# A change to a kernel

A Trainium2 kernel in raw Bass. Each change is traced through the code before it is run; then its result is given, and at the end why.

## The inputs

The reference program's inputs, by name, type and shape:

~~~text
r_dense_features: float32 [2048, 128]
ids: int32 [2048, 26]
tbl_0: float32 [1000, 128]
tbl_1: float32 [1250, 128]
tbl_2: float32 [1250, 128]
tbl_3: float32 [1250, 128]
tbl_4: float32 [1000, 128]
tbl_5: float32 [1250, 128]
tbl_6: float32 [12500, 128]
tbl_7: float32 [125000, 128]
tbl_8: float32 [1000, 128]
tbl_9: float32 [12500, 128]
tbl_10: float32 [1000, 128]
tbl_11: float32 [1250, 128]
tbl_12: float32 [1000, 128]
tbl_13: float32 [1250, 128]
tbl_14: float32 [1250, 128]
tbl_15: float32 [1250, 128]
tbl_16: float32 [1000, 128]
tbl_17: float32 [1000, 128]
tbl_18: float32 [12500, 128]
tbl_19: float32 [12500, 128]
tbl_20: float32 [1250, 128]
tbl_21: float32 [1000, 128]
tbl_22: float32 [1000, 128]
tbl_23: float32 [12500, 128]
tbl_24: float32 [1000, 128]
tbl_25: float32 [12500, 128]
W_top1: float32 [607, 512]
b_top1: float32 [512]
W_top2: float32 [512, 256]
b_top2: float32 [256]
W_top3: float32 [256, 1]
~~~

## The kernel

This version passes the check below.

~~~python
from contextlib import ExitStack
import numpy as np
import concourse.bass as bass
from concourse import mybir
P = 128
BATCH = 2048
D = 128
FIELDS = 26
FEATURES = FIELDS + 1
TILE = 256
TILES = BATCH // TILE
SUBS = TILE // P
H1, H2 = 512, 256
ONE_HOT = [0, 4, 8, 10, 12, 16, 17]
GATHERED = [f for f in range(FIELDS) if f not in ONE_HOT]
OH = len(ONE_HOT)
OH_ROWS = 1000
CHUNKS = 8
OH_P = OH_ROWS // CHUNKS
HALF = CHUNKS // 2
GATHERS = len(GATHERED)
WEIGHT_LOADS = 9
GROUP = 4
GROUPS = -(-GATHERS // GROUP)
FIRST_GROUP = GATHERS - (GROUPS - 1) * GROUP
TURN_SLOTS = 4
AHEAD = 2
BANK = 512
FPAD = 32
QUAD = 4
COLS = FEATURES - 1
QUADS = P // QUAD
PER = 8
GRAMS = QUADS // PER
ORDER = [0] + [1 + f for f in ONE_HOT] + [1 + f for f in GATHERED]
PAIRS = FEATURES * COLS // 2
STRIPS = [(i, 4, i + 4, FEATURES - i - 4) for i in range(0, FEATURES - 4, 4)]
CORNERS = [(i, min(3, FEATURES - 1 - i), i + 1, min(3, FEATURES - 1 - i)) for i in range(0, FEATURES - 1, 4)]
RECTS = [[STRIPS[0], STRIPS[4], CORNERS[6]], [STRIPS[1], STRIPS[3]], [STRIPS[2], STRIPS[5]] + CORNERS[:6]]
PAIR_CHUNKS = len(RECTS)
CHUNK_ROWS = [sum(n * m for _, n, _, m in rects) for rects in RECTS]
assert max(CHUNK_ROWS) <= P
def pair_start(i):
    return i * COLS - i * (i - 1) // 2
def lay_out_w1(w):
    chunks = []
    for rects in RECTS:
        chunk, at = np.zeros((P, w.shape[1]), w.dtype), 0
        for i0, n, j0, m in rects:
            for i in range(i0, i0 + n):
                for j in range(j0, j0 + m):
                    if i < j:
                        a, b = sorted((ORDER[i], ORDER[j]))
                        chunk[at] = w[D + pair_start(a) + b - a - 1]
                    at += 1
        chunks.append(chunk)
    return np.stack(chunks + [w[:D], w[D + PAIRS:]])
MOVES = sum(len(rects) for rects in RECTS)
F32 = mybir.dt.float32
F32R = mybir.dt.float32r
F16 = mybir.dt.float16
I32 = mybir.dt.int32
ALU = mybir.AluOpType
ACT = mybir.ActivationFunctionType
L1_BLOCKS = H1 // P
L2_BLOCKS = H2 // P
MLP_USES = L1_BLOCKS + L2_BLOCKS + 1
def build(nc, x_t, ids_gather, ids_one_hot, tables, w1, b1, w2, b2, w3, out):
    with ExitStack() as ctx:
        def sb(name, shape, dt=F32):
            return ctx.enter_context(nc.sbuf_tensor(name, shape, dt))
        def psum(name, shape):
            return ctx.enter_context(nc.psum_tensor(name, shape, F32))
        def sem(name):
            return ctx.enter_context(nc.semaphore(name))
        ident = sb("ident", [P, P])
        select = sb("select", [P, OH, P], F16)
        row_i = sb("row_i", [P, CHUNKS], I32)
        row_f = sb("row_f", [P, CHUNKS])
        table_parts = sb("table_parts", [P, 2, OH, CHUNKS, D], F32R)
        idx = [sb(f"idx{s}", [P, GATHERS], I32) for s in range(SUBS)]
        oh_ids_h = sb("oh_ids_h", [P, BATCH], F16)
        one_hot = sb("one_hot", [P, 2, CHUNKS, TILE], F32R)
        x_sb = sb("x_sb", [P, BATCH])
        rows = sb("rows", [P, SUBS, GATHERS, D])
        ET = sb("ET", [P, SUBS, QUADS, QUAD, FPAD])
        gram = sb("gram", [P, COLS, TILE])
        z = sb("z", [P, PAIR_CHUNKS, TILE])
        w1_sb = sb("w1_sb", [P, PAIR_CHUNKS + 1, H1])
        w2_sb = sb("w2_sb", [P, L1_BLOCKS, H2])
        w3_sb = sb("w3_sb", [P, L2_BLOCKS])
        b1_sb = sb("b1_sb", [P, L1_BLOCKS])
        b2_sb = sb("b2_sb", [P, L2_BLOCKS])
        h1 = sb("h1", [P, L1_BLOCKS, TILE])
        h2 = sb("h2", [P, L2_BLOCKS, TILE])
        y = sb("y", [1, BATCH])
        table_f32 = ET[:, :, :, :, :].rearrange("p s q r f -> p (s q r f)")[:, 0:OH * CHUNKS * D]
        oh_ids = gram[0:OH, 0:BATCH // TILE, :].rearrange("t j b -> t (j b)").bitcast(I32)
        w1_again = h1[:, 0:H1 // TILE, :].rearrange("p j b -> p (j b)")
        table_f32 = table_f32.rearrange("p (t c d) -> p t c d", t=OH, c=CHUNKS)
        ps_blocks = psum("ps_blocks", [P, TURN_SLOTS * GROUP, P])
        ps_turn = ps_blocks[:, :, :].rearrange("p (slot k) b -> p slot k b", k=GROUP)
        ps_gram = ps_blocks[:, :, :].rearrange("p (slot q) c -> p slot q c", q=PER)
        ps_ids = psum("ps_ids", [P, 2, BANK])
        ps_acc = psum("ps_acc", [P, 2, BANK])
        idx_in = [sem(f"idx_in{s}") for s in range(SUBS)]
        oh_ids_in = sem("oh_ids_in")
        x_in = sem("x_in")
        rows_in = [[sem(f"rows_in{s}_{g}") for g in range(GROUPS)] for s in range(SUBS)]
        w_in = sem("w_in")
        table_in = [sem(f"table_in{t}") for t in range(OH)]
        zeroed = sem("zeroed")
        consts = sem("consts")
        row_f_done = sem("row_f_done")
        ids_zero = sem("ids_zero")
        ids_cast = sem("ids_cast")
        part_hi = sem("part_hi")
        part_lo = sem("part_lo")
        pad_zero = sem("pad_zero")
        w1_summed = sem("w1_summed")
        ids_spread = sem("ids_spread")
        one_hot_done = sem("one_hot_done")
        half_done = sem("half_done")
        look_out = sem("look_out")
        turned = [sem(f"turned{s}") for s in range(SUBS)]
        turn_out = sem("turn_out")
        x_out = sem("x_out")
        gram_done = sem("gram_done")
        gram_out_dve = sem("gram_out_dve")
        gram_out_act = sem("gram_out_act")
        z_in = sem("z_in")
        z_last_in = sem("z_last_in")
        acc_done = sem("acc_done")
        acc_out = sem("acc_out")
        z_read = sem("z_read")
        y_out = sem("y_out")
        def static(i, *tiles):
            return isinstance(i, int) and i in tiles
        def group(g):
            return (FIRST_GROUP, 0) if g == 0 else (GROUP, FIRST_GROUP + (g - 1) * GROUP)
        def gram_block(s, g, r):
            at = s * P + r * QUADS + g * PER
            return (gram[0:COLS, :, at:at + PER],
                    ps_gram[r * FPAD:r * FPAD + COLS, g % 2, :, r * COLS:(r + 1) * COLS].rearrange("i q j -> i j q"))
        def moves(first, count):
            pairs = []
            for c, rects in enumerate(RECTS):
                p = 0
                for i0, n, j0, m in rects:
                    pairs.append((z[p:p + n * m, c, first:first + count],
                                  gram[i0:i0 + n, j0 - 1:j0 - 1 + m, first:first + count]))
                    p += n * m
            return pairs
        def columns(j):
            if not isinstance(j, int) or j < TILES - 1:
                return j * TILE, 0, TILE
            s = j - (TILES - 1)
            return (TILES - 1) * TILE + s * P, s * P, P
        def acc_slot(n):
            return (n + OH) % 2
        def by_sample(features):
            return features.rearrange("d s q r -> d s r q")
        def in_samples(source):
            return source.rearrange("d (s r q) -> d s r q", s=SUBS, r=QUAD)
        block = ctx.enter_context(nc.Block())
        @block.sync
        def _(sp):
            def load_idx(first, s):
                sp.dma_start(idx[s][:, :], ids_gather[bass.ds(first, P), :]).then_inc(idx_in[s], 16)
            def next_idx(i, s):
                first = sp.snap((i + 1) * TILE + s * P)
                sp.wait_ge(turned[s], GROUPS * (i + 1))
                load_idx(first, s)
            def move_pairs(i):
                copies = sp.snap(2 * SUBS * GRAMS * (i + 1))
                sp.wait_ge(gram_out_act, copies)
                sp.wait_ge(gram_out_dve, copies)
                if not static(i, 0):
                    sp.wait_ge(z_read, i)
                for to, source in moves(0, TILE):
                    sp.dma_start(to, source).then_inc(z_in, 16)
            def move_last_pairs():
                sp.wait_ge(z_read, TILES - 1)
                for s in range(SUBS):
                    copies = 2 * GRAMS * (SUBS * (TILES - 1) + s + 1)
                    sp.wait_ge(gram_out_act, copies)
                    sp.wait_ge(gram_out_dve, copies)
                    if s == 0:
                        for to, source in moves(0, P):
                            sp.dma_start(to, source).then_inc(z_in, 16)
                    else:
                        for to, source in moves(P, P)[0::2]:
                            sp.dma_start(to, source).then_inc(z_last_in, 16)
            for s in range(SUBS):
                load_idx(s * P, s)
            sp.dma_start(oh_ids[:, :], ids_one_hot).then_inc(oh_ids_in, 16)
            for t in range(OH):
                sp.dma_start(table_f32[0:OH_P, t, :, :], tables[ONE_HOT[t]].rearrange(
                    "(p c) d -> p c d", c=CHUNKS)).then_inc(table_in[t], 16)
            sp.dma_start(x_sb[:, :], x_t).then_inc(x_in, 16)
            for c in range(PAIR_CHUNKS + 1):
                sp.dma_start(w1_sb[:, c, :], w1[c, :, :]).then_inc(w_in, 16)
            sp.dma_start(w1_again, w1[PAIR_CHUNKS + 1, :, :]).then_inc(w_in, 16)
            sp.dma_start(w2_sb[:, :, :], w2.rearrange("(c p) n -> p c n", p=P)).then_inc(w_in, 16)
            sp.dma_start(w3_sb[:, :], w3).then_inc(w_in, 16)
            sp.dma_start(b1_sb[:, :], b1).then_inc(w_in, 16)
            sp.dma_start(b2_sb[:, :], b2).then_inc(w_in, 16)
            def tile(i):
                for s in range(SUBS):
                    next_idx(i, s)
                move_pairs(i)
            tile(0)
            with sp.Fori(1, TILES - 1) as i:
                tile(i)
            move_last_pairs()
        @block.gpsimd
        def _(pool):
            pool.memset(ident[:, :], 0.0).then_inc(zeroed, 1)
            pool.memset(select[:, :, :], 0.0).then_inc(zeroed, 1)
            pool.iota(row_i[:, :], pattern=[[1, CHUNKS]], base=0, channel_multiplier=CHUNKS).then_inc(consts, 1)
            pool.wait_ge(zeroed, 2)
            pool.affine_select(out=ident[:, :], in_=ident[:, :], compare_op=ALU.not_equal, fill=1.0, base=0,
                               pattern=[[-1, P]], channel_multiplier=1).then_inc(consts, 1)
            pool.affine_select(out=select[:, :, :], in_=select[:, :, :], compare_op=ALU.not_equal, fill=1.0,
                               base=0, pattern=[[-1, OH], [0, P]], channel_multiplier=1).then_inc(consts, 1)
            def gather(s):
                for n, f in enumerate(GATHERED):
                    pool.indirect_dma_start(
                        out=rows[:, s, n, :], out_offset=None, in_=tables[f],
                        in_offset=bass.IndirectOffsetOnAxis(ap=idx[s][:, n:n + 1], axis=0),
                    ).then_inc(rows_in[s][(n + GROUP - FIRST_GROUP) // GROUP], 16)
            for s in range(SUBS):
                pool.wait_ge(idx_in[s], 16)
                gather(s)
            landed = [pool.alloc_register(f"landed{s}") for s in range(SUBS)]
            for s in range(SUBS):
                pool.reg_mov(landed[s], 32)
            with pool.Fori(1, TILES) as i:
                for s in range(SUBS):
                    count = pool.snap(landed[s])
                    pool.wait_ge(turned[s], GROUPS * i)
                    pool.wait_ge(idx_in[s], count)
                    pool.reg_add(landed[s], landed[s], 16)
                    gather(s)
        @block.vector
        def _(dve):
            dve.memset(oh_ids_h[:, :], 0.0).then_inc(ids_zero, 1)
            dve.wait_ge(consts, 3)
            dve.tensor_copy(row_f[:, :], row_i[:, :]).then_inc(row_f_done, 1)
            dve.wait_ge(oh_ids_in, 16)
            dve.wait_ge(ids_zero, 1)
            dve.tensor_copy(oh_ids_h[0:OH, :], oh_ids[:, :]).then_inc(ids_cast, 1)
            dve.wait_ge(row_f_done, 1)
            def low_part(t):
                dve.wait_ge(part_hi, t + 1)
                dve.tensor_tensor(table_parts[0:OH_P, 1, t, :, :], table_f32[0:OH_P, t, :, :],
                                  table_parts[0:OH_P, 0, t, :, :], ALU.subtract).then_inc(part_lo, 1)
            def one_hots(i, ts):
                for t in ts:
                    dve.wait_ge(ids_spread, OH * i + t + 1)
                    for h in range(2):
                        if t >= 2:
                            dve.wait_ge(half_done, 2 * (OH * i + t - 2) + h + 1)
                        elif not static(i, 0) and t == 0 and h == 0:
                            dve.wait_ge(half_done, 2 * OH * i)
                        dve.tensor_tensor(
                            one_hot[0:OH_P, t % 2, h * HALF:(h + 1) * HALF, :],
                            ps_ids[0:OH_P, t % 2, 0:TILE].unsqueeze(1).to_broadcast([OH_P, HALF, TILE]),
                            row_f[0:OH_P, h * HALF:(h + 1) * HALF].unsqueeze(2).to_broadcast([OH_P, HALF, TILE]),
                            ALU.is_equal).then_inc(one_hot_done, 1)
            def gram_out(i, s):
                if s == 0 and not static(i, 0):
                    dve.wait_ge(z_in, 16 * MOVES * i)
                for g in range(GRAMS):
                    dve.wait_ge(gram_done, GRAMS * (SUBS * i + s) + g + 1)
                    for r in (0, 1):
                        dve.tensor_copy(*gram_block(s, g, r)).then_inc(gram_out_dve, 1)
            def tile(i, more=True):
                one_hots(i, range(AHEAD, OH))
                if static(i, 0):
                    dve.memset(ET[:, :, :, :, FEATURES:FPAD], 0.0).then_inc(pad_zero, 1)
                gram_out(i, 0)
                if more:
                    one_hots(i + 1, range(AHEAD))
                gram_out(i, 1)
                if static(i, 0):
                    dve.wait_ge(w_in, 16 * WEIGHT_LOADS)
                    dve.tensor_tensor(w1_sb[:, PAIR_CHUNKS, :], w1_sb[:, PAIR_CHUNKS, :], w1_again,
                                      ALU.add).then_inc(w1_summed, 1)
            for t in range(OH):
                if t < AHEAD:
                    one_hots(0, [t])
                low_part(t)
            dve.wait_ge(part_lo, OH)
            tile(0)
            with dve.Fori(1, TILES - 1) as i:
                tile(i)
            tile(TILES - 1, more=False)
        @block.scalar
        def _(act):
            for t in range(OH):
                act.wait_ge(table_in[t], 16)
                act.activation(table_parts[0:OH_P, 0, t, :, :], table_f32[0:OH_P, t, :, :], ACT.Copy).then_inc(part_hi, 1)
            act.wait_ge(x_in, 16)
            act.wait_ge(part_lo, OH)
            def dense_out(i):
                if not static(i, 0):
                    act.wait_ge(gram_done, SUBS * GRAMS * i)
                act.activation(by_sample(ET[:, :, :, :, 0]), in_samples(x_sb[:, bass.ds(i * TILE, TILE)]),
                               ACT.Copy).then_inc(x_out, 1)
            def looked_up_out(i, t):
                act.wait_ge(half_done, 2 * (OH * i + t + 1))
                act.activation(by_sample(ET[:, :, :, :, 1 + t]), in_samples(ps_acc[:, t % 2, 0:TILE]),
                               ACT.Copy).then_inc(look_out, 1)
            def turned_out(i, s, g):
                act.wait_ge(turned[s], GROUPS * i + g + 1)
                k, f = group(g)
                f += 1 + OH
                act.activation(ET[:, s, :, :, f:f + k].rearrange("d q r f -> d f r q"),
                               ps_turn[:, g % TURN_SLOTS, 0:k, :].rearrange("d f (r q) -> d f r q", q=QUADS),
                               ACT.Copy).then_inc(turn_out, 1)
            def gram_out(i, s, g):
                if s == 0 and g == 0 and not static(i, 0):
                    act.wait_ge(z_in, 16 * MOVES * i)
                act.wait_ge(gram_done, GRAMS * (SUBS * i + s) + g + 1)
                for r in (2, 3):
                    act.activation(*gram_block(s, g, r), ACT.Copy).then_inc(gram_out_act, 1)
            def relu(j, n, out, bias):
                act.wait_ge(acc_done, MLP_USES * j + n + 1)
                act.activation(out, ps_acc[:, acc_slot(n), 0:columns(j)[2]], ACT.Relu, bias=bias).then_inc(acc_out, 1)
            def layer_1_out(j, ms):
                for m in ms:
                    relu(j, m, h1[:, m, 0:columns(j)[2]], b1_sb[:, m:m + 1])
            def layer_2_out(j):
                for m in range(L2_BLOCKS):
                    relu(j, L1_BLOCKS + m, h2[:, m, 0:columns(j)[2]], b2_sb[:, m:m + 1])
            def layer_3_out(j):
                first, _, count = columns(j)
                act.wait_ge(acc_done, MLP_USES * (j + 1))
                act.activation(y[:, bass.ds(first, count)], ps_acc[0:1, acc_slot(MLP_USES - 1), 0:count],
                               ACT.Copy).then_inc(acc_out, 1)
            def tile(i, last=False):
                dense_out(i)
                for t in range(OH):
                    looked_up_out(i, t)
                    if 0 <= t - 1 < GROUPS:
                        turned_out(i, 0, t - 1)
                if static(i, 1):
                    act.wait_ge(w1_summed, 1)
                if not static(i, 0):
                    layer_1_out(i - 1, [0])
                for g in range(GRAMS):
                    gram_out(i, 0, g)
                if not static(i, 0):
                    layer_1_out(i - 1, range(1, L1_BLOCKS))
                for g in range(GROUPS):
                    turned_out(i, 1, g)
                if not static(i, 0) and not last:
                    layer_2_out(i - 1)
                for g in range(GRAMS):
                    if g == GRAMS - 1 and not static(i, 0) and not last:
                        layer_3_out(i - 1)
                    gram_out(i, 1, g)
            tile(0)
            act.wait_ge(w_in, 16 * WEIGHT_LOADS)
            with act.Fori(1, TILES - 1) as i:
                tile(i)
            tile(TILES - 1, last=True)
            act.wait_ge(gram_out_act, 2 * SUBS * GRAMS * TILES)
            act.wait_ge(gram_out_dve, 2 * SUBS * GRAMS * TILES)
            for to, source in moves(P, P)[1::2]:
                act.dma_start(to, source).then_inc(z_last_in, 16)
            layer_2_out(TILES - 2)
            layer_3_out(TILES - 2)
            for j in (TILES - 1, TILES):
                layer_1_out(j, range(L1_BLOCKS))
                layer_2_out(j)
                layer_3_out(j)
            act.wait_ge(acc_out, MLP_USES * (TILES + 1))
            act.dma_start(out.rearrange("b o -> o b"), y[:, :]).then_inc(y_out, 16)
            act.wait_ge(y_out, 16)
        @block.tensor
        def _(pe):
            def spread_ids(i, t):
                pe.matmul(ps_ids[0:OH_P, t % 2, 0:TILE], select[:, t, 0:OH_P], oh_ids_h[:, bass.ds(i * TILE, TILE)],
                          start=True, stop=True).then_inc(ids_spread, 1)
            def spread_ahead(i):
                if not static(i, 0):
                    pe.wait_ge(one_hot_done, 2 * OH * i)
                for t in range(2):
                    spread_ids(i, t)
            def look_up(i, t):
                if t >= 2:
                    pe.wait_ge(look_out, OH * i + t - 1)
                elif t == 0 and static(i, 1):
                    pe.wait_ge(look_out, OH)
                elif t == 0 and not static(i, 0):
                    pe.wait_ge(acc_out, MLP_USES * (i - 1))
                if static(i, 0):
                    pe.wait_ge(part_lo, t + 1)
                for h in range(2):
                    pe.wait_ge(one_hot_done, 2 * (OH * i + t) + h + 1)
                    for c in range(HALF):
                        for part in range(2):
                            last = pe.matmul(ps_acc[:, t % 2, 0:TILE], table_parts[0:OH_P, part, t, h * HALF + c, :],
                                             one_hot[0:OH_P, t % 2, h * HALF + c, :], start=(h + c + part == 0),
                                             stop=(h == 1 and c == HALF - 1 and part == 1))
                    last.then_inc(half_done, 1)
                if t + 2 < OH:
                    spread_ids(i, t + 2)
            def turn(i, s, g):
                if g >= TURN_SLOTS:
                    pe.wait_ge(turn_out, GROUPS * (SUBS * i + s) + g + 1 - TURN_SLOTS)
                elif g == 0 and not (static(i, 0) and s == 0):
                    pe.wait_ge(gram_out_dve, 2 * GRAMS * (SUBS * i + s))
                    pe.wait_ge(gram_out_act, 2 * GRAMS * (SUBS * i + s))
                count, f = group(g)
                pe.wait_ge(rows_in[s][g], 16 * count * (i + 1))
                for k in range(count):
                    last = pe.transpose(ps_turn[:, g % TURN_SLOTS, k, :], rows[:, s, f + k, :], ident[:, :])
                last.then_inc(turned[s], 1)
            def grams(i, s, g):
                if s == 0 and g == 0:
                    pe.wait_ge(x_out, i + 1)
                    pe.wait_ge(look_out, OH * (i + 1))
                if g == 0:
                    pe.wait_ge(turn_out, GROUPS * (SUBS * i + s + 1))
                elif g >= 2:
                    pe.wait_ge(gram_out_dve, 2 * (GRAMS * (SUBS * i + s) + g - 1))
                    pe.wait_ge(gram_out_act, 2 * (GRAMS * (SUBS * i + s) + g - 1))
                for q in range(PER):
                    quad = ET[:, s, g * PER + q, :, :]
                    last = pe.matmul(ps_gram[:, g % 2, q, 0:QUAD * COLS], quad, quad[:, :, 1:FEATURES],
                                     start=True, stop=True)
                last.then_inc(gram_done, 1)
            def layer_1(j, ms):
                first, at, count = columns(j)
                lone = isinstance(j, int) and j >= TILES - 1
                for m in ms:
                    if m >= 2:
                        pe.wait_ge(acc_out, MLP_USES * j + m - 1)
                    elif lone:
                        pe.wait_ge(acc_out, MLP_USES * j)
                    else:
                        pe.wait_ge(look_out, OH * (j + 2) - 1 + m)
                    w = slice(m * P, (m + 1) * P)
                    pe.matmul(ps_acc[:, acc_slot(m), 0:count], w1_sb[:, PAIR_CHUNKS, w], x_sb[:, bass.ds(first, count)],
                              start=True, stop=False)
                    if m == 0 and lone and j == TILES:
                        pe.wait_ge(z_last_in, 16 * MOVES)
                    elif m == 0:
                        pe.wait_ge(z_in, 16 * MOVES * (j + 1))
                    for c, k in enumerate(CHUNK_ROWS):
                        last = pe.matmul(ps_acc[:, acc_slot(m), 0:count], w1_sb[0:k, c, w], z[0:k, c, at:at + count],
                                         start=False, stop=(c == PAIR_CHUNKS - 1))
                    last.then_inc(acc_done, 1)
            def layer_2(j):
                count = columns(j)[2]
                for m in range(L2_BLOCKS):
                    pe.wait_ge(acc_out, MLP_USES * j + L1_BLOCKS)
                    for c in range(L1_BLOCKS):
                        last = pe.matmul(ps_acc[:, acc_slot(L1_BLOCKS + m), 0:count], w2_sb[:, c, m * P:(m + 1) * P],
                                         h1[:, c, 0:count], start=(c == 0), stop=(c == L1_BLOCKS - 1))
                        if m == 0 and c == 0:
                            last.then_inc(z_read, 1)
                    last.then_inc(acc_done, 1)
            def layer_3(j):
                count = columns(j)[2]
                pe.wait_ge(acc_out, MLP_USES * (j + 1) - 1)
                for c in range(L2_BLOCKS):
                    last = pe.matmul(ps_acc[0:1, acc_slot(MLP_USES - 1), 0:count], w3_sb[:, c:c + 1], h2[:, c, 0:count],
                                     start=(c == 0), stop=(c == L2_BLOCKS - 1))
                last.then_inc(acc_done, 1)
            def tile(i, last=False):
                for t in range(OH):
                    look_up(i, t)
                    if 0 <= t - 1 < GROUPS:
                        turn(i, 0, t - 1)
                if not last:
                    spread_ahead(i + 1)
                if static(i, 0):
                    pe.wait_ge(pad_zero, 1)
                else:
                    layer_1(i - 1, [0])
                for g in range(GRAMS):
                    grams(i, 0, g)
                if not static(i, 0):
                    layer_1(i - 1, range(1, L1_BLOCKS))
                for g in range(GROUPS):
                    turn(i, 1, g)
                if not static(i, 0) and not last:
                    layer_2(i - 1)
                for g in range(GRAMS):
                    if g == GRAMS - 1 and not static(i, 0) and not last:
                        layer_3(i - 1)
                    grams(i, 1, g)
            pe.wait_ge(consts, 3)
            pe.wait_ge(ids_cast, 1)
            spread_ahead(0)
            tile(0)
            pe.wait_ge(x_in, 16)
            pe.wait_ge(w_in, 16 * WEIGHT_LOADS)
            pe.wait_ge(w1_summed, 1)
            with pe.Fori(1, TILES - 1) as i:
                tile(i)
            tile(TILES - 1, last=True)
            layer_2(TILES - 2)
            layer_3(TILES - 2)
            for j in (TILES - 1, TILES):
                layer_1(j, range(L1_BLOCKS))
                layer_2(j)
                layer_3(j)
def kernel(**inputs):
    import concourse.bacc as bacc
    from concourse.bass_utils import run_bass_kernel_spmd
    nc = bacc.Bacc("TRN2", target_bir_lowering=False, num_devices=1)
    arrays = {}
    def given(name, array):
        arrays[name] = np.ascontiguousarray(array)
        return nc.dram_tensor(name, arrays[name].shape, mybir.dt.from_np(arrays[name].dtype), kind="ExternalInput").ap()
    ids = np.asarray(inputs["ids"])
    x_t = given("x_t", np.asarray(inputs["r_dense_features"]).T)
    ids_gather = given("ids_gather", ids[:, GATHERED])
    ids_one_hot = given("ids_one_hot", ids[:, ONE_HOT].T)
    tables = [given(f"tbl_{f}", np.asarray(inputs[f"tbl_{f}"])) for f in range(FIELDS)]
    w1 = given("w1", lay_out_w1(np.asarray(inputs["W_top1"])))
    b1 = given("b1", np.asarray(inputs["b_top1"]).reshape(L1_BLOCKS, P).T)
    w2 = given("w2", np.asarray(inputs["W_top2"]))
    b2 = given("b2", np.asarray(inputs["b_top2"]).reshape(L2_BLOCKS, P).T)
    w3 = given("w3", np.asarray(inputs["W_top3"]).reshape(L2_BLOCKS, P).T)
    out = nc.dram_tensor("out", (BATCH, 1), F32, kind="ExternalOutput").ap()
    build(nc, x_t, ids_gather, ids_one_hot, tables, w1, b1, w2, b2, w3, out)
    r = run_bass_kernel_spmd(nc, [arrays], core_ids=[0])
    return r.results[0]["out"]
~~~

## The check

Each version is built for the chip and then run in the instruction-level simulator with its race detector on. The run must end, and the outputs must be finite and agree with the reference within bounds. A version can fail by a data race, a semaphore race, a deadlock, NaN or inf, wrong values, a read of memory that it has not written, or a refusal by the build. The simulator fills memory that was never written with NaN and refuses most reads of bytes that still belong to an earlier tile. The race detector takes semaphore waits and drains, with what follows from them, as order. Queue order serves between TensorE's matmuls and transposes, except in the row-tile case below; on another engine it does not order a compute instruction's write after an earlier compute instruction's read, whatever the distance. It also counts as data races, when nothing orders them, two engines on one PSUM bank and 32-partition quadrant, reads included; two matmuls from different row tiles of one tiling mode into one bank and quadrant; and two Pool instructions in which different Q7 cores both read or both write the same 16 partitions, the cores being counted from each operand's start partition. A wait on an engine's compute instruction covers its earlier compute instructions. Most reads of SBUF or PSUM bytes last written under another tensor's name are refused, padding included.

## Change 1, to the kernel above

~~~diff
--- before.py
+++ after.py
@@ -19,7 +19,7 @@
 OH_P = OH_ROWS // CHUNKS
 HALF = CHUNKS // 2
 GATHERS = len(GATHERED)
-WEIGHT_LOADS = 9
+WEIGHT_LOADS = 7
 GROUP = 4
 GROUPS = -(-GATHERS // GROUP)
 FIRST_GROUP = GATHERS - (GROUPS - 1) * GROUP
@@ -39,7 +39,8 @@
 RECTS = [[STRIPS[0], STRIPS[4], CORNERS[6]], [STRIPS[1], STRIPS[3]], [STRIPS[2], STRIPS[5]] + CORNERS[:6]]
 PAIR_CHUNKS = len(RECTS)
 CHUNK_ROWS = [sum(n * m for _, n, _, m in rects) for rects in RECTS]
-assert max(CHUNK_ROWS) <= P
+Z_ROWS = max(CHUNK_ROWS)
+assert Z_ROWS <= P and Z_ROWS == CHUNK_ROWS[-1]
 def pair_start(i):
     return i * COLS - i * (i - 1) // 2
 def lay_out_w1(w):
@@ -56,6 +57,7 @@
         chunks.append(chunk)
     return np.stack(chunks + [w[:D], w[D + PAIRS:]])
 MOVES = sum(len(rects) for rects in RECTS)
+LAST_BY_POOL = 4
 F32 = mybir.dt.float32
 F32R = mybir.dt.float32r
 F16 = mybir.dt.float16
@@ -64,6 +66,7 @@
 ACT = mybir.ActivationFunctionType
 L1_BLOCKS = H1 // P
 L2_BLOCKS = H2 // P
+PART_PRODUCTS = [(0, 0), (1, 0), (0, 1)]
 MLP_USES = L1_BLOCKS + L2_BLOCKS + 1
 def build(nc, x_t, ids_gather, ids_one_hot, tables, w1, b1, w2, b2, w3, out):
     with ExitStack() as ctx:
@@ -86,17 +89,21 @@
         ET = sb("ET", [P, SUBS, QUADS, QUAD, FPAD])
         gram = sb("gram", [P, COLS, TILE])
         z = sb("z", [P, PAIR_CHUNKS, TILE])
-        w1_sb = sb("w1_sb", [P, PAIR_CHUNKS + 1, H1])
-        w2_sb = sb("w2_sb", [P, L1_BLOCKS, H2])
+        z_parts = sb("z_parts", [P, 2, PAIR_CHUNKS, TILE], F32R)
+        w1_dense = sb("w1_dense", [P, H1])
+        w1_parts = sb("w1_parts", [P, 2, PAIR_CHUNKS, H1], F32R)
+        w2_parts = sb("w2_parts", [P, 2, L1_BLOCKS, H2], F32R)
         w3_sb = sb("w3_sb", [P, L2_BLOCKS])
         b1_sb = sb("b1_sb", [P, L1_BLOCKS])
         b2_sb = sb("b2_sb", [P, L2_BLOCKS])
         h1 = sb("h1", [P, L1_BLOCKS, TILE])
-        h2 = sb("h2", [P, L2_BLOCKS, TILE])
-        y = sb("y", [1, BATCH])
+        h1_parts = sb("h1_parts", [P, 2, L1_BLOCKS, TILE], F32R)
+        h2 = h1[:, 0:L2_BLOCKS, :]
+        y = x_sb[0:1, :]
         table_f32 = ET[:, :, :, :, :].rearrange("p s q r f -> p (s q r f)")[:, 0:OH * CHUNKS * D]
         oh_ids = gram[0:OH, 0:BATCH // TILE, :].rearrange("t j b -> t (j b)").bitcast(I32)
-        w1_again = h1[:, 0:H1 // TILE, :].rearrange("p j b -> p (j b)")
+        gram_room = gram[:, BATCH // TILE:BATCH // TILE + 3 * H1 // TILE, :].rearrange("p (n j) b -> p n (j b)", n=3)
+        w1_again = gram_room[:, 2, :]
         table_f32 = table_f32.rearrange("p (t c d) -> p t c d", t=OH, c=CHUNKS)
         ps_blocks = psum("ps_blocks", [P, TURN_SLOTS * GROUP, P])
         ps_turn = ps_blocks[:, :, :].rearrange("p (slot k) b -> p slot k b", k=GROUP)
@@ -107,6 +114,7 @@
         oh_ids_in = sem("oh_ids_in")
         x_in = sem("x_in")
         rows_in = [[sem(f"rows_in{s}_{g}") for g in range(GROUPS)] for s in range(SUBS)]
+        w_dense_in = sem("w_dense_in")
         w_in = sem("w_in")
         table_in = [sem(f"table_in{t}") for t in range(OH)]
         zeroed = sem("zeroed")
@@ -130,9 +138,14 @@
         gram_out_act = sem("gram_out_act")
         z_in = sem("z_in")
         z_last_in = sem("z_last_in")
+        z_pool_in = sem("z_pool_in")
+        z_hi = sem("z_hi")
+        z_lo = sem("z_lo")
+        w_hi = sem("w_hi")
+        w_lo = sem("w_lo")
+        h1_lo = sem("h1_lo")
         acc_done = sem("acc_done")
         acc_out = sem("acc_out")
-        z_read = sem("z_read")
         y_out = sem("y_out")
         def static(i, *tiles):
             return isinstance(i, int) and i in tiles
@@ -151,11 +164,11 @@
                                   gram[i0:i0 + n, j0 - 1:j0 - 1 + m, first:first + count]))
                     p += n * m
             return pairs
-        def columns(j):
-            if not isinstance(j, int) or j < TILES - 1:
-                return j * TILE, 0, TILE
-            s = j - (TILES - 1)
-            return (TILES - 1) * TILE + s * P, s * P, P
+        w1_rooms = [z[:, 0:H1 // TILE, :].rearrange("p c b -> p (c b)"), gram_room[:, 0, :], gram_room[:, 1, :]]
+        weight_pieces = [(w1_rooms[c], w1_parts[:, :, c, :]) for c in (1, 2, 0)]
+        weight_pieces.append((h1[:, :, :].rearrange("p c b -> p (c b)"),
+                              w2_parts[:, :, :, :].rearrange("p part c n -> p part (c n)")))
+        IN_GRAM = 2
         def acc_slot(n):
             return (n + OH) % 2
         def by_sample(features):
@@ -172,15 +185,17 @@
                 sp.wait_ge(turned[s], GROUPS * (i + 1))
                 load_idx(first, s)
             def move_pairs(i):
+                if static(i, 0):
+                    sp.wait_ge(w_lo, IN_GRAM + 1)
                 copies = sp.snap(2 * SUBS * GRAMS * (i + 1))
                 sp.wait_ge(gram_out_act, copies)
                 sp.wait_ge(gram_out_dve, copies)
                 if not static(i, 0):
-                    sp.wait_ge(z_read, i)
+                    sp.wait_ge(z_lo, i)
                 for to, source in moves(0, TILE):
                     sp.dma_start(to, source).then_inc(z_in, 16)
             def move_last_pairs():
-                sp.wait_ge(z_read, TILES - 1)
+                sp.wait_ge(z_lo, TILES - 1)
                 for s in range(SUBS):
                     copies = 2 * GRAMS * (SUBS * (TILES - 1) + s + 1)
                     sp.wait_ge(gram_out_act, copies)
@@ -189,7 +204,7 @@
                         for to, source in moves(0, P):
                             sp.dma_start(to, source).then_inc(z_in, 16)
                     else:
-                        for to, source in moves(P, P)[0::2]:
+                        for to, source in moves(P, P)[LAST_BY_POOL:]:
                             sp.dma_start(to, source).then_inc(z_last_in, 16)
             for s in range(SUBS):
                 load_idx(s * P, s)
@@ -198,10 +213,11 @@
                 sp.dma_start(table_f32[0:OH_P, t, :, :], tables[ONE_HOT[t]].rearrange(
                     "(p c) d -> p c d", c=CHUNKS)).then_inc(table_in[t], 16)
             sp.dma_start(x_sb[:, :], x_t).then_inc(x_in, 16)
-            for c in range(PAIR_CHUNKS + 1):
-                sp.dma_start(w1_sb[:, c, :], w1[c, :, :]).then_inc(w_in, 16)
-            sp.dma_start(w1_again, w1[PAIR_CHUNKS + 1, :, :]).then_inc(w_in, 16)
-            sp.dma_start(w2_sb[:, :, :], w2.rearrange("(c p) n -> p c n", p=P)).then_inc(w_in, 16)
+            sp.dma_start(w1_dense[:, :], w1[PAIR_CHUNKS, :, :]).then_inc(w_dense_in, 16)
+            sp.dma_start(w1_again, w1[PAIR_CHUNKS + 1, :, :]).then_inc(w_dense_in, 16)
+            for c in (1, 2, 0):
+                sp.dma_start(w1_rooms[c], w1[c, :, :]).then_inc(w_in, 16)
+            sp.dma_start(h1[:, :, :], w2.rearrange("(c p) n -> p c n", p=P)).then_inc(w_in, 16)
             sp.dma_start(w3_sb[:, :], w3).then_inc(w_in, 16)
             sp.dma_start(b1_sb[:, :], b1).then_inc(w_in, 16)
             sp.dma_start(b2_sb[:, :], b2).then_inc(w_in, 16)
@@ -242,6 +258,11 @@
                     pool.wait_ge(idx_in[s], count)
                     pool.reg_add(landed[s], landed[s], 16)
                     gather(s)
+            pool.wait_ge(z_lo, TILES - 1)
+            pool.wait_ge(gram_out_act, 2 * SUBS * GRAMS * TILES)
+            pool.wait_ge(gram_out_dve, 2 * SUBS * GRAMS * TILES)
+            for to, source in moves(P, P)[:LAST_BY_POOL]:
+                pool.dma_start(to, source).then_inc(z_pool_in, 16)
         @block.vector
         def _(dve):
             dve.memset(oh_ids_h[:, :], 0.0).then_inc(ids_zero, 1)
@@ -249,7 +270,8 @@
             dve.tensor_copy(row_f[:, :], row_i[:, :]).then_inc(row_f_done, 1)
             dve.wait_ge(oh_ids_in, 16)
             dve.wait_ge(ids_zero, 1)
-            dve.tensor_copy(oh_ids_h[0:OH, :], oh_ids[:, :]).then_inc(ids_cast, 1)
+            for part in (slice(0, TILE), slice(TILE, BATCH)):
+                dve.tensor_copy(oh_ids_h[0:OH, part], oh_ids[:, part]).then_inc(ids_cast, 1)
             dve.wait_ge(row_f_done, 1)
             def low_part(t):
                 dve.wait_ge(part_hi, t + 1)
@@ -275,27 +297,48 @@
                     dve.wait_ge(gram_done, GRAMS * (SUBS * i + s) + g + 1)
                     for r in (0, 1):
                         dve.tensor_copy(*gram_block(s, g, r)).then_inc(gram_out_dve, 1)
+            def cut_weights(pieces):
+                for n in pieces:
+                    weights, parts = weight_pieces[n]
+                    dve.wait_ge(w_hi, n + 1)
+                    dve.tensor_tensor(parts[:, 1, :], weights, parts[:, 0, :], ALU.subtract).then_inc(w_lo, 1)
+            def cut_z(j):
+                dve.wait_ge(z_hi, j + 1)
+                dve.tensor_tensor(z_parts[0:Z_ROWS, 1, :, :], z[0:Z_ROWS, :, :], z_parts[0:Z_ROWS, 0, :, :],
+                                  ALU.subtract).then_inc(z_lo, 1)
+            def cut_h1(j):
+                for m in range(L1_BLOCKS):
+                    dve.wait_ge(acc_out, MLP_USES * j + m + 1)
+                    dve.tensor_tensor(h1_parts[:, 1, m, :], h1[:, m, :], h1_parts[:, 0, m, :],
+                                      ALU.subtract).then_inc(h1_lo, 1)
             def tile(i, more=True):
                 one_hots(i, range(AHEAD, OH))
                 if static(i, 0):
-                    dve.memset(ET[:, :, :, :, FEATURES:FPAD], 0.0).then_inc(pad_zero, 1)
+                    dve.wait_ge(w_dense_in, 32)
+                    dve.tensor_tensor(w1_dense[:, :], w1_dense[:, :], w1_again, ALU.add).then_inc(w1_summed, 1)
+                    cut_weights(range(IN_GRAM))
+                    dve.wait_ge(w1_summed, 1)
+                    dve.wait_ge(w_lo, IN_GRAM)
+                else:
+                    cut_z(i - 1)
                 gram_out(i, 0)
+                if not static(i, 0):
+                    cut_h1(i - 1)
                 if more:
                     one_hots(i + 1, range(AHEAD))
                 gram_out(i, 1)
                 if static(i, 0):
-                    dve.wait_ge(w_in, 16 * WEIGHT_LOADS)
-                    dve.tensor_tensor(w1_sb[:, PAIR_CHUNKS, :], w1_sb[:, PAIR_CHUNKS, :], w1_again,
-                                      ALU.add).then_inc(w1_summed, 1)
+                    cut_weights(range(IN_GRAM, len(weight_pieces)))
             for t in range(OH):
                 if t < AHEAD:
                     one_hots(0, [t])
                 low_part(t)
-            dve.wait_ge(part_lo, OH)
             tile(0)
             with dve.Fori(1, TILES - 1) as i:
                 tile(i)
             tile(TILES - 1, more=False)
+            cut_z(TILES - 1)
+            cut_h1(TILES - 1)
         @block.scalar
         def _(act):
             for t in range(OH):
@@ -303,6 +346,9 @@
                 act.activation(table_parts[0:OH_P, 0, t, :, :], table_f32[0:OH_P, t, :, :], ACT.Copy).then_inc(part_hi, 1)
             act.wait_ge(x_in, 16)
             act.wait_ge(part_lo, OH)
+            act.activation(ET[:, :, :, :, FEATURES:FPAD].rearrange("d s q r f -> d (s q r) f"),
+                           ident[:, 0:1].unsqueeze(2).to_broadcast([P, SUBS * P, FPAD - FEATURES]),
+                           ACT.Copy).then_inc(pad_zero, 1)
             def dense_out(i):
                 if not static(i, 0):
                     act.wait_ge(gram_done, SUBS * GRAMS * i)
@@ -325,19 +371,29 @@
                 act.wait_ge(gram_done, GRAMS * (SUBS * i + s) + g + 1)
                 for r in (2, 3):
                     act.activation(*gram_block(s, g, r), ACT.Copy).then_inc(gram_out_act, 1)
-            def relu(j, n, out, bias):
-                act.wait_ge(acc_done, MLP_USES * j + n + 1)
-                act.activation(out, ps_acc[:, acc_slot(n), 0:columns(j)[2]], ACT.Relu, bias=bias).then_inc(acc_out, 1)
-            def layer_1_out(j, ms):
-                for m in ms:
-                    relu(j, m, h1[:, m, 0:columns(j)[2]], b1_sb[:, m:m + 1])
+            def cut_weights(n):
+                weights, parts = weight_pieces[n]
+                act.activation(parts[:, 0, :], weights, ACT.Copy).then_inc(w_hi, 1)
+            def cut_z(j):
+                act.wait_ge(z_in, 16 * MOVES * (j + 1))
+                if static(j, TILES - 1):
+                    act.wait_ge(z_last_in, 16 * (MOVES - LAST_BY_POOL))
+                    act.wait_ge(z_pool_in, 16 * LAST_BY_POOL)
+                act.activation(z_parts[0:Z_ROWS, 0, :, :], z[0:Z_ROWS, :, :], ACT.Copy).then_inc(z_hi, 1)
+            def relu(n, out, bias):
+                return act.activation(out, ps_acc[:, acc_slot(n), 0:TILE], ACT.Relu, bias=bias)
+            def layer_1_out(j):
+                for m in range(L1_BLOCKS):
+                    act.wait_ge(acc_done, MLP_USES * j + m + 1)
+                    relu(m, h1[:, m, :], b1_sb[:, m:m + 1])
+                    relu(m, h1_parts[:, 0, m, :], b1_sb[:, m:m + 1]).then_inc(acc_out, 1)
             def layer_2_out(j):
                 for m in range(L2_BLOCKS):
-                    relu(j, L1_BLOCKS + m, h2[:, m, 0:columns(j)[2]], b2_sb[:, m:m + 1])
+                    act.wait_ge(acc_done, MLP_USES * j + L1_BLOCKS + m + 1)
+                    relu(L1_BLOCKS + m, h2[:, m, :], b2_sb[:, m:m + 1]).then_inc(acc_out, 1)
             def layer_3_out(j):
-                first, _, count = columns(j)
                 act.wait_ge(acc_done, MLP_USES * (j + 1))
-                act.activation(y[:, bass.ds(first, count)], ps_acc[0:1, acc_slot(MLP_USES - 1), 0:count],
+                act.activation(y[:, bass.ds(j * TILE, TILE)], ps_acc[0:1, acc_slot(MLP_USES - 1), 0:TILE],
                                ACT.Copy).then_inc(acc_out, 1)
             def tile(i, last=False):
                 dense_out(i)
@@ -345,14 +401,21 @@
                     looked_up_out(i, t)
                     if 0 <= t - 1 < GROUPS:
                         turned_out(i, 0, t - 1)
-                if static(i, 1):
+                    n = t - (OH - len(weight_pieces))
+                    if static(i, 0) and n >= 0:
+                        if n == 0:
+                            act.wait_ge(w_in, 16 * WEIGHT_LOADS)
+                        cut_weights(n)
+                if static(i, 0):
                     act.wait_ge(w1_summed, 1)
-                if not static(i, 0):
-                    layer_1_out(i - 1, [0])
+                    act.wait_ge(w_lo, IN_GRAM)
+                else:
+                    act.wait_ge(w_lo, len(weight_pieces))
+                    cut_z(i - 1)
                 for g in range(GRAMS):
                     gram_out(i, 0, g)
                 if not static(i, 0):
-                    layer_1_out(i - 1, range(1, L1_BLOCKS))
+                    layer_1_out(i - 1)
                 for g in range(GROUPS):
                     turned_out(i, 1, g)
                 if not static(i, 0) and not last:
@@ -362,21 +425,16 @@
                         layer_3_out(i - 1)
                     gram_out(i, 1, g)
             tile(0)
-            act.wait_ge(w_in, 16 * WEIGHT_LOADS)
             with act.Fori(1, TILES - 1) as i:
                 tile(i)
             tile(TILES - 1, last=True)
-            act.wait_ge(gram_out_act, 2 * SUBS * GRAMS * TILES)
-            act.wait_ge(gram_out_dve, 2 * SUBS * GRAMS * TILES)
-            for to, source in moves(P, P)[1::2]:
-                act.dma_start(to, source).then_inc(z_last_in, 16)
             layer_2_out(TILES - 2)
             layer_3_out(TILES - 2)
-            for j in (TILES - 1, TILES):
-                layer_1_out(j, range(L1_BLOCKS))
-                layer_2_out(j)
-                layer_3_out(j)
-            act.wait_ge(acc_out, MLP_USES * (TILES + 1))
+            cut_z(TILES - 1)
+            layer_1_out(TILES - 1)
+            layer_2_out(TILES - 1)
+            layer_3_out(TILES - 1)
+            act.wait_ge(acc_out, MLP_USES * TILES)
             act.dma_start(out.rearrange("b o -> o b"), y[:, :]).then_inc(y_out, 16)
             act.wait_ge(y_out, 16)
         @block.tensor
@@ -392,10 +450,6 @@
             def look_up(i, t):
                 if t >= 2:
                     pe.wait_ge(look_out, OH * i + t - 1)
-                elif t == 0 and static(i, 1):
-                    pe.wait_ge(look_out, OH)
-                elif t == 0 and not static(i, 0):
-                    pe.wait_ge(acc_out, MLP_USES * (i - 1))
                 if static(i, 0):
                     pe.wait_ge(part_lo, t + 1)
                 for h in range(2):
@@ -433,42 +487,44 @@
                     last = pe.matmul(ps_gram[:, g % 2, q, 0:QUAD * COLS], quad, quad[:, :, 1:FEATURES],
                                      start=True, stop=True)
                 last.then_inc(gram_done, 1)
-            def layer_1(j, ms):
-                first, at, count = columns(j)
-                lone = isinstance(j, int) and j >= TILES - 1
-                for m in ms:
+            def layer_1_dense(j, m):
+                if m >= 2:
+                    pe.wait_ge(acc_out, MLP_USES * j + m - 1)
+                elif static(j, TILES - 1):
+                    pe.wait_ge(acc_out, MLP_USES * j)
+                else:
+                    pe.wait_ge(look_out, OH * (j + 2) - 1 + m)
+                pe.matmul(ps_acc[:, acc_slot(m), 0:TILE], w1_dense[:, m * P:(m + 1) * P],
+                          x_sb[:, bass.ds(j * TILE, TILE)], start=True, stop=False)
+            def layer_1_pairs(j, m):
+                if m == 0:
+                    pe.wait_ge(z_lo, j + 1)
+                for c, k in enumerate(CHUNK_ROWS):
+                    for w_part, z_part in PART_PRODUCTS:
+                        last = pe.matmul(ps_acc[:, acc_slot(m), 0:TILE], w1_parts[0:k, w_part, c, m * P:(m + 1) * P],
+                                         z_parts[0:k, z_part, c, :], start=False,
+                                         stop=(c == PAIR_CHUNKS - 1 and (w_part, z_part) == PART_PRODUCTS[-1]))
+                last.then_inc(acc_done, 1)
+            def layer_1(j):
+                for m in range(L1_BLOCKS):
                     if m >= 2:
-                        pe.wait_ge(acc_out, MLP_USES * j + m - 1)
-                    elif lone:
-                        pe.wait_ge(acc_out, MLP_USES * j)
-                    else:
-                        pe.wait_ge(look_out, OH * (j + 2) - 1 + m)
-                    w = slice(m * P, (m + 1) * P)
-                    pe.matmul(ps_acc[:, acc_slot(m), 0:count], w1_sb[:, PAIR_CHUNKS, w], x_sb[:, bass.ds(first, count)],
-                              start=True, stop=False)
-                    if m == 0 and lone and j == TILES:
-                        pe.wait_ge(z_last_in, 16 * MOVES)
-                    elif m == 0:
-                        pe.wait_ge(z_in, 16 * MOVES * (j + 1))
-                    for c, k in enumerate(CHUNK_ROWS):
-                        last = pe.matmul(ps_acc[:, acc_slot(m), 0:count], w1_sb[0:k, c, w], z[0:k, c, at:at + count],
-                                         start=False, stop=(c == PAIR_CHUNKS - 1))
-                    last.then_inc(acc_done, 1)
+                        layer_1_dense(j, m)
+                    layer_1_pairs(j, m)
             def layer_2(j):
-                count = columns(j)[2]
                 for m in range(L2_BLOCKS):
-                    pe.wait_ge(acc_out, MLP_USES * j + L1_BLOCKS)
                     for c in range(L1_BLOCKS):
-                        last = pe.matmul(ps_acc[:, acc_slot(L1_BLOCKS + m), 0:count], w2_sb[:, c, m * P:(m + 1) * P],
-                                         h1[:, c, 0:count], start=(c == 0), stop=(c == L1_BLOCKS - 1))
-                        if m == 0 and c == 0:
-                            last.then_inc(z_read, 1)
+                        if m == 0:
+                            pe.wait_ge(h1_lo, L1_BLOCKS * j + c + 1)
+                        for w_part, h_part in PART_PRODUCTS:
+                            last = pe.matmul(ps_acc[:, acc_slot(L1_BLOCKS + m), 0:TILE],
+                                             w2_parts[:, w_part, c, m * P:(m + 1) * P], h1_parts[:, h_part, c, :],
+                                             start=(c == 0 and (w_part, h_part) == PART_PRODUCTS[0]),
+                                             stop=(c == L1_BLOCKS - 1 and (w_part, h_part) == PART_PRODUCTS[-1]))
                     last.then_inc(acc_done, 1)
             def layer_3(j):
-                count = columns(j)[2]
                 pe.wait_ge(acc_out, MLP_USES * (j + 1) - 1)
                 for c in range(L2_BLOCKS):
-                    last = pe.matmul(ps_acc[0:1, acc_slot(MLP_USES - 1), 0:count], w3_sb[:, c:c + 1], h2[:, c, 0:count],
+                    last = pe.matmul(ps_acc[0:1, acc_slot(MLP_USES - 1), 0:TILE], w3_sb[:, c:c + 1], h2[:, c, :],
                                      start=(c == 0), stop=(c == L2_BLOCKS - 1))
                 last.then_inc(acc_done, 1)
             def tile(i, last=False):
@@ -481,11 +537,13 @@
                 if static(i, 0):
                     pe.wait_ge(pad_zero, 1)
                 else:
-                    layer_1(i - 1, [0])
+                    pe.wait_ge(w_lo, len(weight_pieces))
+                    for m in range(2):
+                        layer_1_dense(i - 1, m)
                 for g in range(GRAMS):
                     grams(i, 0, g)
                 if not static(i, 0):
-                    layer_1(i - 1, range(1, L1_BLOCKS))
+                    layer_1(i - 1)
                 for g in range(GROUPS):
                     turn(i, 1, g)
                 if not static(i, 0) and not last:
@@ -494,9 +552,12 @@
                     if g == GRAMS - 1 and not static(i, 0) and not last:
                         layer_3(i - 1)
                     grams(i, 1, g)
+                if not static(i, 0) and not last:
+                    pe.wait_ge(acc_out, MLP_USES * i)
             pe.wait_ge(consts, 3)
             pe.wait_ge(ids_cast, 1)
             spread_ahead(0)
+            pe.wait_ge(ids_cast, 2)
             tile(0)
             pe.wait_ge(x_in, 16)
             pe.wait_ge(w_in, 16 * WEIGHT_LOADS)
@@ -506,10 +567,11 @@
             tile(TILES - 1, last=True)
             layer_2(TILES - 2)
             layer_3(TILES - 2)
-            for j in (TILES - 1, TILES):
-                layer_1(j, range(L1_BLOCKS))
-                layer_2(j)
-                layer_3(j)
+            for m in range(2):
+                layer_1_dense(TILES - 1, m)
+            layer_1(TILES - 1)
+            layer_2(TILES - 1)
+            layer_3(TILES - 1)
 def kernel(**inputs):
     import concourse.bacc as bacc
     from concourse.bass_utils import run_bass_kernel_spmd
~~~

### Trace

1. The diff in order.
 - `WEIGHT_LOADS` goes from 9 to 7. `Z_ROWS`, `LAST_BY_POOL = 4` and `PART_PRODUCTS` are new.
 - SBUF: `z_parts`, `w1_dense`, `w1_parts`, `w2_parts` and `h1_parts` are new. `h2` becomes a view of `h1`, `y` of row 0 of `x_sb`, and `w1_again` and two w1 rooms of `gram[:, 8:14]`; another room is in `z`, and w2 lands in `h1`.
 - Semaphores: `w_dense_in`, `z_pool_in`, `z_hi`, `z_lo`, `w_hi`, `w_lo`, `h1_lo` are new; `z_read` goes.
 - SP: `move_pairs` waits on `w_lo` and `z_lo`; the last moves are split with Pool.
 - DVE: the cast has two parts, the pad memset and `wait_ge(part_lo, OH)` go, and `cut_weights`, `cut_z`, `cut_h1` arrive.
 - ACT: pad write from `ident`, high parts, double relu, one tail tile.
 - PE: `look_up` loses its acc waits, layer 1 is split into dense and pairs, `layer_2` waits on `h1_lo` per chunk, and the tile ends with an `acc_out` wait.

2. Space, bytes per partition: ident 512, select 1792, row_i and row_f 64, table_parts 57344, idx 152, oh_ids_h 4096, one_hot 16384, x_sb 8192, rows 19456, ET 32768, gram 26624, z 3072, z_parts 6144, w1_dense 2048, w1_parts 12288, w2_parts 8192, w3/b1/b2 32, h1 4096, h1_parts 8192. The total is 211448. SBUF on trn2 has about 208 KiB = 212992 usable. It fits by about 1.5 KiB, and rounding the small tensors adds only around a hundred bytes. `y` and `h2` no longer take space.

3. Shapes. `CHUNK_ROWS` is 92+28+4 = 124, 76+44 = 120, 60+12+54 = 126, so the assert holds and `MOVES` = 13. Does `cut_z` read unwritten rows of `z[0:126]`? Chunks 0 and 1 were filled on all 128 partitions by w1 chunk 0 in `z[:, 0:H1 // TILE, :]`, and chunk 2 has all 126 rows written by moves. The matmuls use only `0:k`. Nothing unwritten is read.

4. Pad write: `ident[:, 0:1]` holds 1.0 on partition 0, so the pad is not all zero. It reaches only stationary columns 27..31, giving output rows r*32+27 and up; `gram_block` reads r*32 to r*32+25. Values are harmless. ACT waited for `part_lo` 7, which DVE raises after `consts` 3, so `ident` is complete and the `table_f32` reads are over. The [P, 256, 5] shape matches on both sides.

5. Weights. `w_in` receives 3+1+3 = 7 increments of 16, and `w_dense_in` gets 32. Rooms in `gram[:, 8:14]` miss `oh_ids` at `[0:7, 0:8]`. Before writing gram, DVE waits `w1_summed` 1 and `w_lo` 2; so does ACT. `move_pairs(0)` waits `w_lo` 3, and piece 2 is the `z` room. `h1` is first rewritten in tile 1 after ACT's `w_lo` 4. All reads of the rooms precede their reuse.

6. The cast: `spread_ahead(0)` reads columns 0:256 after `ids_cast` 1; everything later follows `ids_cast` 2. The removed DVE `part_lo` wait protected only the ET memset, which has moved.

7. `y` in `x_sb`: `layer_3_out(j)` writes columns of tile j after `acc_done` 7(j+1). PE's `layer_1_dense(j)` is earlier in PE order, and ACT's own `dense_out(j)` read reaches it through `x_out`, the PE wait in `grams`, then `acc_done`. Ordered.

8. `z_parts`: ACT `cut_z(i-1)` overwrites what `layer_1(i-2)` read; in tile i-1 ACT passed `layer_3_out(i-2)`, with `acc_done` 7(i-1). SP's next move waits `z_lo`, which follows `z_hi`. In the tail, ACT waits z_in 104*8/8*8 — restated: `z_in` 16*13*8 = 1664, `z_last_in` 144, `z_pool_in` 64, matching 9 SP and 4 Pool moves.

9. Deadlock on a middle tile: PE does pairs once `z_lo` i arrives; ACT relus give `acc_out`; DVE `cut_h1` gives `h1_lo`; PE turns, layer 2, grams. DVE needs only `spread_ahead(i+1)`, issued earlier, before `gram_out(i, 1)`. ACT's `layer_3_out` stands before `gram_out(i,1,3)` and PE's `layer_3` before `grams(i,1,3)`. No cycle appears.

10. PSUM slots across tiles: `acc_slot(n) = (n + 7) % 2`. Dense m=0 takes slot 1 after the t=5 lookup is out, m=1 slot 0 after t=6. Tile 1's `look_up` t=0 loses its wait, but `grams(0,0,0)` already waited `look_out` 7. Later tiles are covered by the closing `acc_out` 7i.

11. PSUM inside layer 2. Old code: `pe.wait_ge(acc_out, MLP_USES * j + L1_BLOCKS)` before every block. New code for m=0: `pe.wait_ge(h1_lo, L1_BLOCKS * j + c + 1)`. Block n=4 uses slot (4+7)%2 = 1. Its previous user is layer-1 block m=2, slot (2+7)%2 = 1, read by two relus. Is that read over when c=0 writes? `h1_lo` 4j+1 implies only `acc_out` 7j+1, block 0. The dense m=3 matmul waits `acc_out` 7j+2, block 1. Block 2's relus give 7j+3, which neither covers.

12. In the loop something else may cover it. GROUPS = 5 and TURN_SLOTS = 4, so `turn(i, 1, 4)` waits `turn_out` 5(2i+1)+1, produced by ACT's `turned_out(i,1,0)` after `layer_1_out(i-1)`. A wait on that covers the earlier relus. For j = 0..5 the slot is therefore safe. For j = 6, `layer_2(6)` follows all of tile 7, turns included, and is safe too.

13. The tail with j = 7: `layer_1(7)` is followed directly by `layer_2(7)`. PE's last waits are `z_lo` 8, `acc_out` 50 (m=2), `acc_out` 51 (m=3), then `h1_lo` 29. Block 2's relus complete at `acc_out` 52. The c=0 matmuls, and c=1 after `h1_lo` 30, write `ps_acc[:, 1, 0:256]` while ACT's two relus may still read that bank. Only c=2, with `h1_lo` 31, would imply 52. Could DVE order help? `h1_lo` 29 follows only `acc_out` 50. No other path exists; the PSUM page of the Trainium skill states that a PE write against a ScalarE read in one bank and quadrant collides without arbitration.

14. Remaining `h1` reuse: `layer_2_out` writes `h1[:, 0:2]` after layer 2 finished, which needed `h1_lo` 4j+4, so DVE's reads are over. The next `layer_1_out` waits `acc_done` beyond `layer_3`. Block m=1 of layer 2 in slot 0 comes after `h1_lo` 32, hence after block 3's read.

15. The one fault found is the tail write into PSUM slot 1, unordered with ACT's read of layer-1 block 2. Even if timing usually keeps them apart, no semaphore orders them, so the race detector is expected to report it. Build, space, counts and liveness look sound up to there. The forecast is a data race.

Verdict before the run: it fails with a data race (chance of passing: 6 in 100).

### Result

The version failed with a data race.

~~~text
PsumBankConflict: PSUM bank conflict (core 0): Activation READ(ps_acc) and the earlier PE WRITE(ps_acc) both use PSUM bank 7, partitions 0-31, and nothing orders them: the earlier instruction is PE instruction #2276 and engine Activation is only synchronized with PE instructions through #2260.
Prior Instruction I-2329 :  PE Matmult out=[dt.float32@ps_acc_set+512:[[1024, 128], [1, 256]]] in=[dt.float32r@h1_parts_set+1280:[[2048, 128], [1, 256]], dt.float32r@w2_parts_set+256:[[2048, 128], [1, 128]]] start_tensor_calc=False stop_tensor_calc=False tile_size=(128, 128) tile_position=(0, 0) 
Current Instruction I-1135 : ACT Activation wait:S[acc_done]>=52 out=[dt.float32@h1_set+512:[[1024, 128], [1, 256]]] in=[dt.float32@ps_acc_set+512:[[1024, 128], [1, 256]], dt.float32@b1_sb_set+2:[[4, 128], [1, 1]], 1, 0] func=ActivationFunctionType.Relu 
~~~

## Trying a fix

Step 13 found this. Activation's `acc_done` >= 52 relu reads block 2 of j = 7; PE's matmul on `w2_parts_set+256` is chunk 1 of `layer_2(7)`. Both use bank 7. PE must first wait for `acc_out` 7j+3, which `layer_2` can supply once for every j.

~~~diff
--- before.py
+++ after.py
@@ -512,4 +512,5 @@
                     layer_1_pairs(j, m)
             def layer_2(j):
+                pe.wait_ge(acc_out, MLP_USES * j + L1_BLOCKS - 1)
                 for m in range(L2_BLOCKS):
                     for c in range(L1_BLOCKS):
~~~

For j = 7 the new wait is for 52, raised by the second relu of block 2, so both reads precede the first write to slot 1. The relus need only `acc_done` from matmuls already issued, so no cycle arises. Slot 0 stays covered by `h1_lo` 32 before block m=1. No space or count changes. The remaining risk is wrong values or a fault in the short tail that the stop hid; the recount finds none. Chance of passing: 92 in 100.

The patched version passed the check.

The run confirms that the extra wait removes the report and that no later conflict shows in the tail; the patched version was not run on a chip. The patch cures the fault. For j up to 6 the order was already there, so the wait adds none. At j = 7 it gives up only the overlap of chunks 0 and 1 with block 2's relus. The wait could also stand in the tail alone, before `layer_2(TILES - 1)`; no run tested that.

## Why change 1 failed

A wait for the inputs of an accumulation does not by itself free its destination: the first write also needs the last reader of that PSUM slot to be done. In `layer_2` the slot's last reader is layer-1 block 2, two blocks later than the input that chunk 0 needs. Before the change, `pe.wait_ge(acc_out, MLP_USES * j + L1_BLOCKS)` covered all four blocks of layer 1 and so protected the slot as well.

On a chip nothing orders the pair either. The Trainium skill's PSUM page says such an overlap raises `PSUM_COLLISION` and corrupts reads, and the c=0 `start` write would also overwrite block 2's sums. How often the two overlap is not run.

The trace in hindsight. The forecast was right, and step 13, resting on steps 11 and 12, decided it. The message shows the c=1 write; by the code, c=0 is unordered too. Two slips change nothing: in step 8 the product `104*8/8*8` is 832, and only the restated 1664 holds; in step 14 `layer_2_out` writes `h1[:, 0]` after block m=0 of layer 2, not after all of layer 2, but that block already needed `h1_lo` 4j+4.

The recount gives the trace's figures: 211448 bytes; chunk rows 124, 120 and 126; 13 moves; 1664, 144 and 64 in the tail.

The patched version keeps the tight space, the ones in the pad and the reuse of `gram`, `z`, `h1` and `x_sb`, so steps 2 to 8 hold as far as the check goes. Its pass also bears out the liveness of step 9 there. No second fault showed.

To carry over. When one wait before an accumulation is split into finer waits for its inputs, check that they still cover the last reader of the PSUM slot being overwritten. Check the tail apart from the loop, where other waits may hide the gap.
